# A change to a kernel

A Trainium2 kernel in raw Bass. Each change is traced through the code before it is run; then its result is given, and at the end why.

## The inputs

From the reference program:

~~~python
kernel_name = 'mk_decoder_postln_d1_seqx_r4_7d43ac'
~~~

The reference program's inputs, by name, type and shape:

~~~text
x: float32 [32, 256, 256]
ctx_1024: float32 [32, 256, 256]
mask_BxSxS2_bf0: bool [32, 256, 256]
L0_attn_lmlg: float32 [256]
L0_attn_theta: float32 [256]
L0_attn_last_conv_init: float32 [256]
L0_xattn_Wq: float32 [256, 256]
L0_xattn_bq: float32 [256]
L0_xattn_Wk: float32 [256, 256]
L0_xattn_bk: float32 [256]
L0_xattn_Wv: float32 [256, 256]
L0_xattn_bv: float32 [256]
L0_xattn_ln_g: float32 [256]
L0_xattn_ln_b: float32 [256]
L0_ffn_scale: float32 [256]
L0_ffn_centroids: float32 [8, 256]
L0_ffn_up_w: float32 [8, 256, 1024]
L0_ffn_down_w: float32 [8, 512, 256]
~~~

## The kernel

This version passes the check below. Parts that the changes do not touch are left out, as marked.

~~~python
import numpy as np
import concourse.bass as bass
from concourse import mybir
from contextlib import ExitStack
F32 = mybir.dt.float32
F32R = mybir.dt.float32r
BF16 = mybir.dt.bfloat16
U32 = mybir.dt.uint32
I32 = mybir.dt.int32
ALU = mybir.AluOpType
ACT = mybir.ActivationFunctionType
AX = mybir.AxisListType
P = 128
SEQ, TOK, C = 32, 256, 256
NCH = C // P
NTC = TOK // P
H = 16
DH = C // H
HPC = H // NCH
E, HID = 8, 512
# ... lines 21 to 32 left out
BIAS = 18
# ... lines 34 to 39 left out
STACK = 3 * DH
AUG = STACK + 1
# ... lines 42 to 45 left out
class Item:
    def __init__(self, i, k):
        self.i, self.k = i, k
        self.runtime = not isinstance(i, int)
    def __add__(self, d):
        return Item(self.i, self.k + d)
    def __sub__(self, d):
        return Item(self.i, self.k - d)
    def mod(self, m):
        return self.k % m
    def times(self, c, j=0):
        return self.i * (UNROLL * c) + (self.k * c + j) if self.runtime else self.k * c + j
    def uses(self, m):
        return self.i * (UNROLL // m) + (self.k // m + 1) if self.runtime else self.k // m + 1
    def edge(self):
        return not 5 <= self.k < SEQ - 3
    def within(self, lo, hi):
        return self.runtime or lo <= self.k < hi
def build(nc, x, ctx_in, lmlg, theta, last_conv, Wq, bq, Wk, bk, Wv, bv, ln_g, ln_b, ffn_scale, centroids, up_w, down_w, out):
    stack = ExitStack()
    with stack:
        def sb(name, shape, dt=F32):
            return stack.enter_context(nc.sbuf_tensor(name, shape, dt))
        def bank(name, scope=stack):
            return scope.enter_context(nc.psum_tensor(name, [P, 512], F32))
        def sem(name):
            return stack.enter_context(nc.semaphore(name))
        q_dram = nc.dram_tensor("q_pieces", (2, NCH, 2, P, TOK), F32)
        k_dram = nc.dram_tensor("k_pieces", (2, NCH, 2, P, TOK), F32)
# ... lines 75 to 90 left out
        def sb1(name, shape, dt=F32):
            return phase1.enter_context(nc.sbuf_tensor(name, shape, dt))
# ... lines 93 to 95 left out
        ct = sb1("ct", [P, 2, NTC, C])
        x1T = sb1("x1T", [P, NCH, TOK])
        ctT = sb1("ctT", [P, NCH, TOK])
        q32 = sb1("q32", [P, NCH, TOK])
        k32 = sb1("k32", [P, NCH, TOK])
        q_hi = sb1("q_hi", [P, NCH, TOK], F32R)
        q_lo = sb1("q_lo", [P, NCH, TOK], F32R)
        k_hi = sb1("k_hi", [P, NCH, TOK], F32R)
        k_lo = sb1("k_lo", [P, NCH, TOK], F32R)
        wq_sb = sb1("wq_sb", [P, NCH, C])
        wk_sb = sb1("wk_sb", [P, NCH, C])
        wv_sb = sb1("wv_sb", [P, NCH, C])
        u = sb1("u", [P, NTC, C])
        VW = DH + 1
        probs = sb1("probs", [P, 8, NTC, TOK])
        v_aug = sb1("v_aug", [P, 4, NTC, H * VW + 32 - VW])
        q_st = sb1("q_st", [P, H, TOK], F32R)
        k_st = sb1("k_st", [P, H, TOK], F32R)
        x1 = sb1("x1", [P, 4, NTC, C])
        qn = sb1("qn", [P, 4, NTC, C])
        oT = sb1("oT", [P, H // 4, TOK])
# ... lines 117 to 124 left out
        bv_cut = sb1("bv_cut", [P, NTC * C], BF16)
# ... lines 126 to 134 left out
        ones_bf = sb1("ones_bf", [P, P], BF16)
        before = sb1("before", [P, P], BF16)
# ... lines 137 to 140 left out
        neg_max = sb1("neg_max_sb", [P, 2, NTC, H])
# ... lines 142 to 147 left out
        rden = sb1("rden", [P, NTC, H])
# ... lines 149 to 169 left out
        M_ps = [bank(n, phase1) for n in ("M0", "M1", "M2")]
        phase1.close()
        def sb2(name, shape, dt=F32):
            return stack.enter_context(nc.sbuf_tensor(name, shape, dt))
        up_hi = sb2("up_hi", [P, E * UPW], F32R)
        sb2("beside_v", [P, 4 * NTC * (H * VW + 32 - VW) - 3 * UPW + 8 * NTC * TOK])
# ... lines 176 to 179 left out
        names = """angles_in past_in params fill setup_pool setup_dve setup_act setup_pe pads ups ident_ok
            x_in0 x_in1 ctx_in0 ctx_in1 conv u_ok ln1 rstd1 x1_ok x1T_pe x1T_ok ctT_pe ctT_ok
            q_pe q_ok k_pe k_ok q_cut k_cut v_pe v_ok q_out0 q_out1 k_out0 k_out1 stack0 stack1 s_pe max_ok
            negT neg_ok neg_out neg_in0 neg_in1 t_pe exp_ok pv o_ev x_pe o_ok qn_pe qn_ok oq_ok lnx rstdx
# ... lines 184 to 186 left out
        x_in, ctx_in_s, q_out, k_out, stack_in = ([s[a + "0"], s[a + "1"]] for a in ("x_in", "ctx_in", "q_out", "k_out", "stack"))
        neg_in, scat = [s["neg_in0"], s["neg_in1"]], [s["scat0"], s["scat1"]]
        def wait(eng, name, item, per=1, j=None):
            if not item.runtime and item.k >= SEQ:
                item, j = Item(0, SEQ - 1), per
            wait_value(eng, name, item.times(per, per if j is None else j))
# ... lines 193 to 200 left out
        def wait_ring(eng, sm, item, ring, per):
            if not item.runtime:
                while item.k >= SEQ:
                    item = item - ring
            wait_value(eng, sm, item.uses(ring) * per)
# ... lines 206 to 208 left out
        def steps(eng, body):
            for n in range(-2, SEQ + 3):
                body(Item(0, n))
        def active(item):
            return item.within(0, SEQ)
# ... lines 214 to 217 left out
        def experts():
# ... lines 219 to 255 left out
            def wait(eng, name, item, per=1, j=None):
                wait_value(eng, name, item.times(per, per if j is None else j))
            def wait_ring(eng, sm, item, ring, per):
                wait_value(eng, sm, item.uses(ring) * per)
            def steps(eng, body):
                lead = 4
                loops = (NTILES - 2 - lead) // UNROLL
                for n in range(-2, lead):
                    body(Item(0, n))
                with eng.Fori(0, loops) as i:
                    for k in range(UNROLL):
                        body(Item(i, lead + k))
                for n in range(lead + UNROLL * loops, NTILES + 2):
                    body(Item(0, n))
            def active(item):
                return item.within(0, NTILES)
# ... lines 272 to 276 left out
            def sync(sp):
                sp.wait_ge(s["t_pe"], H * SEQ)
# ... lines 279 to 313 left out
            def scalar(act):
                a_ = nc.scalar
                a_.activation(gate[0:1, 0:1], neg_half[0:1, :], ACT.Silu)
                tails(act, 1)
                def step(t):
                    m, n = t - 1, t + 1
                    if active(m):
                        wait(act, "gT_pe", m)
                        wait(act, "y_pe", m - 2)
                        a_.activation(gT[:, m.mod(2)], GT_ps[:, :], ACT.Copy).then_inc(z["gT_ok"], 1)
                    if active(t):
                        wait(act, "g_pe", t)
                        wait(act, "gated_ok", m)
                        a_.activation(gate[:, :], G_ps[:, :], ACT.Silu).then_inc(z["gate_ok"], 1)
                    if active(n):
                        wait(act, "xsT_pe", n)
                        wait(act, "a_pe", n - 2)
                        a_.activation(xsT[:, n.mod(2), 0], XT_ps[:, 0:NCH * P], ACT.Copy).then_inc(z["xsT_hi"], 1)
                steps(act, step)
            def tensor(pe):
                t_ = nc.tensor
# ... lines 335 to 338 left out
                def up(ps, xT, off):
                    terms = [(w, src, c) for c in range(NCH) for w, src in ((0, up_hi), (0, up_sb), (1, up_hi))]
                    for k, (w, src, c) in enumerate(terms):
                        last = t_.matmul(ps[:, :], xT[:, w, c * P:(c + 1) * P], src[:, bass.ds(off + c * 2 * HID, HID)],
                                         start=(k == 0), stop=(k == len(terms) - 1))
                    return last
                def step(t):
                    m, n = t - 1, t + 1
                    if active(m):
                        wait(pe, "gated_ok", m)
                        wait(pe, "gT_ok", m - 1)
                        for c in range(HCH):
                            last = t_.transpose(GT_ps[:, c * P:(c + 1) * P], gated[:, c * P:(c + 1) * P], ident[:, :])
                        last.then_inc(z["gT_pe"], 1)
# ... lines 353 to 357 left out
                    if active(n):
                        wait(pe, "xs_ok", n)
                        wait(pe, "xsT_lo", t)
                        for c in range(NCH):
                            last = t_.transpose(XT_ps[:, c * P:(c + 1) * P], xs[:, c * P:(c + 1) * P], ident[:, :])
                        last.then_inc(z["xsT_pe"], 1)
# ... lines 364 to 366 left out
                    if active(m):
# ... lines 368 to 370 left out
                        for c in range(HCH):
                            last = t_.matmul(Y_ps[:, 0:C], gT[:, m.mod(2), c * P:(c + 1) * P], dn_sb[:, bass.ds(off + c * C, C)],
                                             start=(c == 0), stop=(c == HCH - 1))
                        last.then_inc(z["y_pe"], 1)
                steps(pe, step)
            def vector(dve):
# ... lines 377 to 403 left out
                def step(t):
# ... lines 405 to 418 left out
                    nn = t + 2
                    if active(nn):
                        wait_ring(dve, tile_in[nn.mod(RING)], nn, RING, 16)
                        wait(dve, "xsT_pe", n)
                        v.scalar_tensor_tensor(xs[:, :], xr[:, nn.mod(RING), 0:C], xr[:, nn.mod(RING), C:C + 1], scale_bc[:, :],
# ... lines 424 to 439 left out
        with nc.Block() as block:
            @block.sync
            def _(sp):
# ... lines 443 to 448 left out
                def load_context(item):
                    if not active(item):
                        return
                    p = item.mod(2)
                    wait(sp, "ctT_pe", item - 2)
                    sp.dma_start(ct[:, p], c_v[:, bass.ds(item.times(NTC), NTC), :]).then_inc(ctx_in_s[p], 16)
                def write_neg(item, half):
# ... lines 456 to 458 left out
                    wait(sp, "neg_ok", item, 2, half + 1)
                    wait(sp, neg_in[half], item - 2, 16)
                    sp.dma_start(m_dram[p, half], nm_row[:, :].bitcast(F32)).then_inc(s["neg_out"], 16)
                def read_neg(item, half):
# ... lines 463 to 465 left out
                    wait(sp, "neg_out", item, 32, 16 * half + 16)
                    sp.dma_start(q_st[64 * p + STACK:64 * p + AUG, half * HPC:(half + 1) * HPC, :].bitcast(F32),
                                 m_dram[p, half:half + 1]).then_inc(neg_in[half], 16)
                def write_piece(item, dram, w, piece, out):
                    if active(item):
                        sp.dma_start(dram[item.mod(2), :, w].rearrange("o p t -> p o t"), piece[:, :, :].bitcast(F32))\
                            .then_inc(out[item.mod(2)], 16)
                def read_stack(item, half, st, dram, out, once, twice):
# ... lines 474 to 478 left out
                    wait(sp, "t_pe", item - 2, H, HPC * (half + 1))
                    hs = slice(half * HPC, (half + 1) * HPC)
                    pieces = dram[p, half].rearrange("w (c h) t -> (w c) h t", h=HPC)
                    sp.dma_start(st[b + once:b + once + DH, hs, :].bitcast(F32), pieces[0:DH]).then_inc(stack_in[half], 16)
                    sp.dma_start(st[b + twice:b + twice + 2 * DH, hs, :].bitcast(F32), pieces).then_inc(stack_in[half], 16)
                def read_q(item, half):
                    read_stack(item, half, q_st, q_dram, q_out, 0, DH)
                def read_k(item, half):
                    if item.k == 0:
                        sp.wait_ge(s["fill"], 2)
                    read_stack(item, half, k_st, k_dram, k_out, 2 * DH, 0)
                for dst, src in ((lm_t, lmlg), (th_t, theta)):
                    sp.dma_start(dst, bcast(src)).then_inc(s["angles_in"], 16)
                for c in range(NTC):
# ... lines 493 to 498 stand in the diff
                    sp.dma_start(dst[:, :], src.rearrange("(o p) -> p o", p=P), allow_slow_non_contiguous=True).then_inc(s["params"], 16)
                for dst, src in ((g_bc[:, :], ln_g), (b_bc[:, :], ln_b), (scale_bc[:, :], ffn_scale)):
# ... lines 501 to 532 stand in the diff
                    if t.k in UP_STEPS:
                        ups(UP_STEPS.index(t.k))
                steps(sp, step)
                sync2(sp)
            @block.gpsimd
            def _(pool):
                g = nc.gpsimd
                g.memset(ones_bf[:, :], 1.0).then_inc(s["setup_pool"], 1)
                g.memset(ident[:, :], 0.0).then_inc(s["ident_ok"], 1)
# ... lines 542 to 554 left out
                g.memset(bv_cut[:, :], 0.0).then_inc(s["setup_pool"], 1)
# ... lines 556 to 566 left out
                pool.wait_ge(s["setup_dve"], 11)
# ... lines 568 to 632 left out
                def cut(item, src, hi, lo, ready, done, out):
                    if not active(item):
                        return
                    wait(pool, ready, item, 4)
                    wait_ring(pool, out[(item - 1).mod(2)], item - 1, 2, 32)
                    g.tensor_tensor(lo[:, :, :], src, hi[:, :, :].bitcast(F32), ALU.subtract).then_inc(s[done], 1)
                def step(t):
# ... lines 640 to 645 left out
                    if active(a):
                        wait(pool, "x1_ok", a, 2)
                        wait(pool, "x1T_pe", a)
                        g.tensor_tensor(x1[:, a.mod(4)], x1[:, a.mod(4)], b_bc[:, :].unsqueeze(1).to_broadcast([P, NTC, C]),
                                        ALU.add).then_inc(s["x1b_ok"], 1)
                    if n.k > 0:
                        cut(n, q32[:, :, :], q_hi, q_lo, "q_ok", "q_cut", q_out)
                    offset(b)
                    conv_real(t + 3)
# ... lines 655 to 662 stand in the diff
                        p = b.mod(2)
                        wait(pool, "slot_ok", b, SLOT)
                        wait(pool, "id_ok", b)
                        wait(pool, "rms", b, 4)
                        for c in range(NTC):
                            g.indirect_dma_start(out=buckets[:, :], out_offset=bass.IndirectOffsetOnAxis(ap=slot[:, p, c:c + 1], axis=0),
                                                 in_=row[:, p, c, :], in_offset=None, bounds_check=PAD - 1,
                                                 oob_is_err=False).then_inc(scat[p], 16)
                    conv_input(t + 3)
# ... lines 672 to 676 left out
            def _(act):
                a_ = nc.scalar
                act.wait_ge(s["setup_pool"], 1)
                a_.activation(v_aug[:, :, :, :].rearrange("p r k w -> p (r k w)"),
                              ones_bf[:, 0:1].to_broadcast([P, 4 * NTC * (H * VW + 32 - VW)]), ACT.Copy).then_inc(s["fill"], 1)
                act.wait_ge(s["angles_in"], 2 * 16)
                a_.activation(lm_t, lm_t, ACT.Exp).then_inc(s["setup_act"], 1)
                act.wait_ge(s["setup_act"], 1)
                a_.activation(decay_re, lm_t, ACT.Exp, scale=-1.0).then_inc(s["setup_act"], 1)
                act.wait_ge(s["setup_dve"], 8)
                a_.activation(trig[:, 0], angle, ACT.Sin).then_inc(s["setup_act"], 1)
                a_.activation(trig[:, 1], angle2, ACT.Sin).then_inc(s["setup_act"], 1)
                a_.activation(k_st[:, :, :].rearrange("p h t -> p (h t)"),
                              ones_bf[:, 0:1].to_broadcast([P, H * TOK]), ACT.Copy).then_inc(s["fill"], 1)
                def neg_round(item, half, b):
                    wait(act, "negT", item, 2, half + 1)
                    wait_value(act, "neg_out", item.times(32, 16 * half))
                    a_.activation(nm_row[:, :], M_ps[b][0:HPC, 0:TOK], ACT.Copy).then_inc(s["neg_ok"], 1)
                def upper(e):
                    if e == 0:
# ... lines 697 to 699 left out
                        act.wait_ge(s["k_cut"], SEQ)
                        act.wait_ge(s["x1_ok"], 2 * SEQ)
                        for half in range(2):
                            act.wait_ge(stack_in[half], 64 * SEQ)
                    if e == HI_EARLY:
                        act.wait_ge(s["pv"], 4 * SEQ)
                    at = slice(e * UPW, (e + 1) * UPW)
                    a_.activation(up_hi[:, at], up_sb[:, at].bitcast(F32), ACT.Copy).then_inc(z["up_hi"], 1)
                def copy_sums(item, pair):
                    wait(act, "pv", item, 4, 2 * pair + 2)
# ... lines 710 to 715 stand in the diff
                    wait(act, "t_pe", prv, H, h + 1)
                    if h % 4 == 0:
                        used = prv.times(4, h // 4 - 1) if h >= 8 else (prv - 1).times(4, h // 4 + 3)
                        wait_value(act, "pv", used)
# ... lines 720 to 726 stand in the diff
                            exponentials(prv, h + 1)
                        if h == 0:
                            if active(n):
                                wait(act, "x1T_pe", n)
                                wait(act, "q_pe", n - 1, 2)
                                a_.activation(x1T[:, :, :].rearrange("p o t -> p (o t)"), M_ps[0][:, :], ACT.Copy).then_inc(s["x1T_ok"], 1)
                        if h == 14 and active(n):
# ... lines 734 to 743 stand in the diff
                            neg_round(t, 0, 0)
                        if h == 2 and active(a):
                            copy_sums(a, 1)
                        if h == 3:
                            if active(n):
                                wait(act, "q_pe", n, 2)
                                wait(act, "qn_pe", n - 1)
                                wait_ring(act, q_out[(n - 1).mod(2)], n - 1, 2, 32)
                                for dst in (q_hi, q32):
# ... lines 753 to 762 stand in the diff
                                                  bias=bk_sb[:, c:c + 1]).then_inc(s["k_ok"], 1)
                        if h == 3 and active(b):
# ... lines 765 to 775 stand in the diff
                            wait(act, "offset", b - 1)
                            for c in range(NTC):
                                if c:
                                    wait(act, "nx_ok", b, 2, 1)
                                a_.activation(junk[:, :], xw[:, c], ACT.Square, scale=row[:, b.mod(2), c, C:C + 1],
                                              accum_out=nx[:, c:c + 1]).then_inc(s["nx_ok"], 1)
                        if h == 11 and active(prv):
                            copy_sums(prv, 0)
# ... lines 784 to 788 left out
            def _(pe):
                t_ = nc.tensor
                pe.wait_ge(s["ident_ok"], 2)
                def centroid_flip():
                    wait(pe, "qn_ok", Item(0, 0))
                    for c in range(NCH):
                        last = t_.transpose(M_ps[2][:, c * E:(c + 1) * E], cent[:, c * P:(c + 1) * P], ident[0:E, 0:E])
                    last.then_inc(s["setup_pe"], 1)
                def centroid_norms():
                    pe.wait_ge(s["setup_dve"], CENT_SQ)
                    for c in range(NCH):
                        last = t_.matmul(M_ps[2][:, 64:64 + E], ones_r[:, :].bitcast(F32), cent_sq[:, c, :], start=(c == 0), stop=(c == NCH - 1))
                    last.then_inc(s["setup_pe"], 1)
                def flip(dst, src):
                    for oc in range(NCH):
                        for tc in range(NTC):
                            last = t_.transpose(dst[:, oc * TOK + tc * P:oc * TOK + (tc + 1) * P], src[:, tc, oc * P:(oc + 1) * P], ident[:, :])
                    return last
                def neg_flip(item, half, b):
                    wait(pe, "max_ok", item, H, HPC * (half + 1))
                    for c in range(NTC):
                        last = t_.transpose(M_ps[b][0:HPC, c * P:(c + 1) * P], neg_max[:, item.mod(2), c, half * HPC:(half + 1) * HPC], ident[:, :])
                    last.then_inc(s["negT"], 1)
                def weighted_sum(item, grp):
                    wait(pe, "exp_ok", item, H, 4 * grp + 4)
                    if grp == 0:
                        wait(pe, "v_ok", item)
                    wait_value(pe, "o_ev", item.times(2, grp // 2))
                    for kc in range(NTC):
                        for j in range(4):
                            h = 4 * grp + j
                            last = t_.matmul(O_ps[32 * j:32 * j + 32, (grp % 2) * TOK:(grp % 2 + 1) * TOK],
                                             v_aug[:, item.mod(4), kc, h * VW:h * VW + 32], probs[:, h % 8, kc, :],
                                             start=(kc == 0), stop=(kc == NTC - 1))
                    last.then_inc(s["pv"], 1)
                def project(dst, w, xT, oc):
                    for ic in range(NCH):
# ... lines 826 to 831 stand in the diff
                    if h % HPC == 0:
                        wait(pe, stack_in[h // HPC], cur, 64)
                    wait_value(pe, "max_ok", cur.times(H, h - 1))
                    base = 64 * cur.mod(2)
                    for c in range(NTC):
                        last = t_.matmul(S_ps[h % 2][:, c * TOK:(c + 1) * TOK], q_st[base:base + STACK, h, c * P:(c + 1) * P],
                                         k_st[base:base + STACK, h, :], start=True, stop=True)
                    last.then_inc(s["s_pe"], 1)
                def transposed_scores(prv, h):
                    if not active(prv):
                        return
                    if h % HPC == 0:
                        wait(pe, neg_in[h // HPC], prv, 16)
                    wait_value(pe, "exp_ok", prv.times(H, h - 1))
                    base = 64 * prv.mod(2)
                    for c in range(NTC):
                        last = t_.matmul(T_ps[h % 2][:, c * TOK:(c + 1) * TOK], k_st[base:base + AUG, h, c * P:(c + 1) * P],
# ... lines 849 to 855 stand in the diff
                                scores(cur, head)
# ... lines 857 to 863 stand in the diff
                                wait(pe, "qn_ok", t)
# ... lines 865 to 871 stand in the diff
                            centroid_flip()
                        if h == 9 and cur.k == 0:
                            centroid_norms()
                        if h in (2, 3) and active(n):
                            wait(pe, "x1T_ok", n)
                            project(M_ps[0], wq_sb, x1T, h - 2).then_inc(s["q_pe"], 1)
                        if h == 3 and active(b):
                            wait(pe, "x2_ok", b, 2)
                            wait(pe, "neg_ok", prv, 2)
                            if t.edge():
                                wait(pe, "slot_ok", b - 1, SLOT)
                            flip(M_ps[2], row[:, b.mod(2)]).then_inc(s["xnT_pe"], 1)
                        if h in (4, 5) and active(a):
# ... lines 885 to 898 stand in the diff
                            last.then_inc(s["x_pe"], 1)
                        if h == 5 and active(b):
                            wait(pe, "xnT_ok", b)
                            for c in range(NTC):
                                for oc in range(NCH):
                                    last = t_.matmul(M_ps[2][:, c * E:(c + 1) * E], xnT[:, oc, c * P:(c + 1) * P], centT[:, oc, :],
                                                     start=(oc == 0), stop=(oc == NCH - 1))
# ... lines 906 to 915 stand in the diff
                        if h == 10:
                            if active(b):
                                wait(pe, "pick", b, PICK)
                                r0, r1, tot = 64, 64 + E, 64 + 2 * E
                                t_.matmul(M_ps[2][:, r0:r0 + E], before[:, :], onehot_bf[:, 0, :], start=True, stop=True)
                                t_.matmul(M_ps[2][:, r1:r1 + E], before[:, :], onehot_bf[:, 1, :], start=True, stop=False)
                                t_.matmul(M_ps[2][:, r1:r1 + E], ones_bf[:, :], onehot_bf[:, 0, :], start=False, stop=True)
                                t_.matmul(M_ps[2][:, tot:tot + E], ones_bf[:, :], onehot_bf[:, 0, :], start=True, stop=False)
                                t_.matmul(M_ps[2][:, tot:tot + E], ones_bf[:, :], onehot_bf[:, 1, :], start=False, stop=True)\
                                    .then_inc(s["rank_pe"], 1)
                        if h == 9:
                            if active(cur):
# ... lines 928 to 948 stand in the diff
                                pe.wait_ge(s["setup_dve"], SETUP_DVE)
                            wait(pe, "q_ok", n, 4)
                            if t.edge():
                                wait(pe, "neg_ok", prv, 2)
                                wait(pe, "qn_ok", t)
                            for c in range(NTC):
                                for oc in range(NCH):
                                    last = t_.transpose(M_ps[2][:, c * C + oc * P:c * C + (oc + 1) * P],
                                                        q32[:, oc, c * P:(c + 1) * P], ident[:, :])
# ... lines 958 to 971 stand in the diff
            def _(dve):
                v = nc.vector
                done = [0]
                def setup(ins):
                    done[0] += 1
                    ins.then_inc(s["setup_dve"], 1)
                    dve.wait_ge(s["setup_dve"], done[0])
                dve.wait_ge(s["angles_in"], 2 * 16)
# ... lines 980 to 1007 left out
                def bias_pieces():
                    dve.wait_ge(s["params"], PARAMS * 16)
                    for k in range(3):
                        at = slice(32 * k, 32 * k + 1)
                        setup(v.tensor_copy(bv_cut[at, :].rearrange("p (c d) -> p c d", c=NTC), bv_bc[at, :].unsqueeze(1).to_broadcast([1, NTC, C])))
# ... lines 1013 to 1015 left out
                    assert done[0] == BIAS
                def centroids_scaled():
                    dve.wait_ge(s["setup_pe"], 1)
                    ctv = centT[:, :, :].rearrange("p o e -> p (o e)")
                    setup(v.tensor_scalar(ctv, M_ps[2][:, 0:NCH * E], -2.0, None, ALU.mult))
                    setup(v.scalar_tensor_tensor(cent_sq[:, :, :].rearrange("p o e -> p (o e)"), ctv, 0.25, ctv, ALU.mult, ALU.mult))
                    assert done[0] == CENT_SQ
                    for o_ in range(NCH):
                        setup(v.tensor_scalar(centT[:, o_], centT[:, o_], scale_col[:, o_:o_ + 1], None, ALU.mult))
                def centroids_squared():
                    dve.wait_ge(s["setup_pe"], 2)
                    setup(v.tensor_copy(cent_norm[:, :], M_ps[2][:, 64:64 + E]))
                    assert done[0] == SETUP_DVE
# ... lines 1029 to 1034 stand in the diff
                    for c in range(NTC):
                        v.bn_stats(st[:, c], src[:, c]).then_inc(s[name], 1)
                def moments(item, st, mv, name):
                    wait(dve, name, item, 4, 2)
                    dve.sem_inc(s["dve_waits"], 1)
                    for c in range(NTC):
                        v.bn_aggr(mv[:, c], st[:, c]).then_inc(s[name], 1)
                def maxima(cur, h):
                    if not active(cur):
                        return
                    wait(dve, "s_pe", cur, H, h + 1)
                    if h == 0:
                        wait(dve, "negT", cur - 2, 2)
                    v.tensor_reduce(neg_max[:, cur.mod(2), :, h], S_ps[h % 2][:, :].rearrange("p (c t) -> p c t", c=NTC),
                                    AX.X, ALU.max, negate=True).then_inc(s["max_ok"], 1)
                def step(t):
                    cur, prv, nn, a, b = t, t - 1, t + 2, t - 2, t - 3
                    if t.k == -2:
                        first_state()
                    for h in range(H):
                        if h % 2 == 0:
                            maxima(cur, h)
                            maxima(cur, h + 1)
# ... lines 1058 to 1064 left out
                        if h == 3 and active(nn):
                            wait(dve, "x1_ok", nn - 1, 2)
                            wait(dve, "conv", nn, 5)
                            wait_ring(dve, x_in[nn.mod(2)], nn, 2, 16)
                            v.scalar_tensor_tensor(u[:, :, :], state[:, 0], 1.0, xt[:, nn.mod(2)], ALU.add, ALU.mult).then_inc(s["u_ok"], 1)
                        if h == 4 and active(nn):
                            wait(dve, "u_ok", nn)
                            wait(dve, "rstd1", nn - 1, 2)
                            stats(nn, u, st1, "ln1")
                        if h == 5:
                            if active(a):
                                divide(a, 0, 0)
                            if active(nn):
                                moments(nn, st1, mv1, "ln1")
# ... lines 1079 to 1123 left out
                                for c in range(NTC):
                                    wait(dve, "y_ok", a, 4, c + 1)
                                    v.scalar_tensor_tensor(y2[:, c], y1[:, c], rsx[:, 1, c:c + 1], x1[:, a.mod(4), c],
                                                           ALU.mult, ALU.add).then_inc(s["y_ok"], 1)
                        if h == 13 and active(nn):
                            wait(dve, "rstd1", nn, 2)
                            wait(dve, "y_ok", nn - 4, 4)
                            for c in range(NTC):
                                v.tensor_scalar(x1[:, nn.mod(4), c], u[:, c], mv1[:, c, 0:1], rs1[:, 1, c:c + 1],
# ... lines 1133 to 1138 stand in the diff
                            centroids_scaled()
                        if h == 11 and t.k == 0:
                            centroids_squared()
                        if h == 13 and active(a):
                            wait(dve, "y_ok", a, 4)
                            stats(a, y2, st2, "ln2")
                        if h == 14 and active(a):
                            moments(a, st2, mv2, "ln2")
                        for e in LO_AT.get((t.k, h), ()):
# ... lines 1148 to 1152 left out
                def divide(a, c, stage):
                    src = M_ps[1 - c][:, :].rearrange("p (h w) -> p h w", w=32)
                    if stage == 0:
                        wait(dve, "x_pe", a, 2, c + 1)
                        v.reciprocal(rden[:, c], src[:, :, DH]).then_inc(s["o_ok"], 1)
                    else:
                        wait(dve, "o_ok", a, 4, 2 * c + 1)
                        v.tensor_tensor(o[:, c].rearrange("p (h w) -> p h w", w=DH), src[:, :, 0:DH],
                                        rden[:, c].unsqueeze(2).to_broadcast([P, H, DH]), ALU.mult).then_inc(s["o_ok"], 1)
                def add_queries(a, c):
                    if c == 0:
                        wait(dve, "qn_ok", a)
                    wait(dve, "o_ok", a, 4, 2 * c + 2)
# ... lines 1166 to 1173 left out
                def pick(b, stage):
                    ch = choice[:, :].unsqueeze(2).to_broadcast([P, NTC, E])
                    if stage == 0:
# ... lines 1177 to 1179 left out
                        for c in range(NTC):
                            v.scalar_tensor_tensor(dist[:, 1, c], M_ps[2][:, c * E:(c + 1) * E], row[:, b.mod(2), c, C:C + 1], dist[:, 0, c],
# ... lines 1182 to 1198 left out
                def slots(b, stage):
                    if stage == 0:
                        wait(dve, "rank_pe", b)
                        wait(dve, "slot_ok", b - 1, SLOT)
                        v.tensor_tensor(place[:, 0], M_ps[2][:, 64:64 + NTC * E].rearrange("p (c e) -> p c e", c=NTC),
                                        filled[:, :].unsqueeze(1).to_broadcast([P, NTC, E]), ALU.add).then_inc(s["slot_ok"], 1)
                    if stage == 1:
                        wait(dve, "slot_ok", b, SLOT, 2)
                        wait(dve, "pick", b, PICK)
                        v.tensor_tensor(filled[:, :], filled[:, :], M_ps[2][:, 64 + NTC * E:64 + (NTC + 1) * E], ALU.add).then_inc(s["slot_ok"], 1)
# ... lines 1209 to 1223 left out
def kernel(**inputs):
# ... lines 1225 to 1228 left out
    for name in _INS:
        a = np.asarray(inputs[name])
        if name in _BY_CHANNEL:
            lead = a.shape[:-1]
            a = a.reshape(*lead, NCH, HPC, DH).swapaxes(-1, -2).reshape(*lead, C)
# ... lines 1234 to 1240 left out
~~~

## The check

Each version is built for the chip and then run in the instruction-level simulator with its race detector on. The run must end, and the outputs must be finite and agree with the reference within bounds. A version can fail by a data race, a semaphore race, a deadlock, NaN or inf, wrong values, a read of memory that it has not written, or a refusal by the build. The simulator fills memory that was never written with NaN and refuses most reads of bytes that still belong to an earlier tile.

## Change 1, to the kernel above

~~~diff
--- before.py
+++ after.py
@@ -493,6 +493,7 @@
                     sp.dma_start(state[:, 0, c, :], bcast(last_conv)).then_inc(s["past_in"], 16)
                 load_x(Item(0, 0))
                 load_context(Item(0, 0))
+                load_context(Item(0, 1))
                 for dst, src in ((wq_sb, Wq), (wk_sb, Wk), (wv_sb, Wv)):
                     sp.dma_start(dst[:, :, :], src.rearrange("(o p) c -> p o c", p=P)).then_inc(s["params"], 16)
                 for dst, src in ((bq_sb, bq), (bk_sb, bk), (scale_col, ffn_scale)):
@@ -501,32 +502,37 @@
                     sp.dma_start(dst, bcast(src)).then_inc(s["params"], 16)
                 sp.dma_start(bv_bc, bcast(bv)).then_inc(s["params"], 16)
                 sp.dma_start(cent, centroids).then_inc(s["params"], 16)
+                def write_keys(item):
+                    if active(item):
+                        wait(sp, "k_ok", item, 4, 2)
+                    write_piece(item, k_dram, 0, k_hi, k_out)
+                    if active(item):
+                        wait(sp, "k_cut", item)
+                    write_piece(item, k_dram, 1, k_lo, k_out)
                 def ups(e):
                     dst = up_sb[:, e * UPW:(e + 1) * UPW].bitcast(F32).rearrange("p (o n) -> p o n", o=NCH)
                     sp.dma_start(dst, up_w[e].rearrange("(o p) n -> p o n", p=P)).then_inc(s["ups"], 16)
                 def step(t):
-                    nxt = t + 1
+                    nxt, kv = t + 1, t + 2
                     load_x(t + 3)
-                    load_context(t + 3)
+                    load_context(t + 4)
                     write_neg(t - 1, 1)
                     read_neg(t - 1, 1)
+                    if t.k == -2:
+                        write_keys(kv)
                     if active(nxt):
                         for half in range(2):
                             wait(sp, stack_in[half], nxt - 2, 64)
                         wait(sp, "q_ok", nxt, 4, 2)
                     write_piece(nxt, q_dram, 0, q_hi, q_out)
+                    read_k(nxt, 0)
                     if active(nxt):
                         wait(sp, "q_cut", nxt)
                     write_piece(nxt, q_dram, 1, q_lo, q_out)
                     read_q(nxt, 0)
-                    if active(nxt):
-                        wait(sp, "k_ok", nxt, 4, 2)
-                    write_piece(nxt, k_dram, 0, k_hi, k_out)
-                    if active(nxt):
-                        wait(sp, "k_cut", nxt)
-                    write_piece(nxt, k_dram, 1, k_lo, k_out)
+                    if t.k > -2:
+                        write_keys(kv)
                     write_neg(t, 0)
-                    read_k(nxt, 0)
                     read_neg(t, 0)
                     read_q(nxt, 1)
                     read_k(nxt, 1)
@@ -655,8 +661,8 @@
                     if not first:
                         rstd(t + 2, "ln1", 4, mv1, rs1, "rstd1")
                     conv_imag(t + 3, 0)
-                    if n.k > 0:
-                        cut(n, k32[:, :, :], k_hi, k_lo, "k_ok", "k_cut", k_out)
+                    if n.k + 1 > 0:
+                        cut(n + 1, k32[:, :, :], k_hi, k_lo, "k_ok", "k_cut", k_out)
                     conv_imag(t + 3, 1)
                     rstd(a, "lnx", 4, mvx, rsx, "rstdx")
                     if active(b):
@@ -710,6 +716,19 @@
                     if pair == 0:
                         wait(act, "x_pe", item - 1, 2)
                     a_.activation(oT[:, 2 * pair:2 * pair + 2, :].rearrange("p g t -> p (g t)"), O_ps[:, :], ACT.Copy).then_inc(s["o_ev"], 1)
+                def copy_context(item):
+                    if not active(item):
+                        return
+                    wait(act, "ctT_pe", item)
+                    wait(act, "v_pe", item - 1, 2)
+                    a_.activation(ctT[:, :, :].rearrange("p o t -> p (o t)"), M_ps[0][:, :], ACT.Copy).then_inc(s["ctT_ok"], 1)
+                def copy_values(item):
+                    if not active(item):
+                        return
+                    wait(act, "v_pe", item, 2)
+                    wait(act, "pv", item - 4, 4)
+                    a_.activation(v_aug[:, item.mod(4), :, 0:H * VW].rearrange("p k (h w) -> p k h w", w=VW)[:, :, :, 0:DH],
+                                  M_ps[1][:, :].rearrange("p (k h w) -> p k h w", k=NTC, w=DH), ACT.Relu).then_inc(s["v_ok"], 1)
                 def exponentials(prv, h):
                     if not active(prv):
                         return
@@ -720,7 +739,7 @@
                     a_.activation(probs[:, h % 8].rearrange("p k t -> p (k t)"), T_ps[h % 2][:, :], ACT.Exp,
                                   scale=DH ** -0.5).then_inc(s["exp_ok"], 1)
                 def step(t):
-                    prv, n, a, b = t - 1, t + 1, t - 2, t - 3
+                    prv, n, kv, a, b = t - 1, t + 1, t + 2, t - 2, t - 3
                     for h in range(H):
                         if h % 2 == 0:
                             exponentials(prv, h)
@@ -734,10 +753,11 @@
                             wait(act, "qn_pe", n)
                             wait(act, "oq_ok", n - 4, 2)
                             a_.activation(qn[:, n.mod(4)].rearrange("p c d -> p (c d)"), M_ps[2][:, :], ACT.Copy).then_inc(s["qn_ok"], 1)
-                        if h == 15 and active(n + 1):
-                            wait(act, "ctT_pe", n + 1)
-                            wait(act, "v_pe", n, 2)
-                            a_.activation(ctT[:, :, :].rearrange("p o t -> p (o t)"), M_ps[0][:, :], ACT.Copy).then_inc(s["ctT_ok"], 1)
+                        if h == 15 and t.k != -2:
+                            copy_context(kv + 1)
+                        if h == 4 and t.k == -1:
+                            copy_values(kv - 1)
+                            copy_context(kv)
                         if h == 1 and active(prv):
                             neg_round(prv, 1, 2)
                         if h == 9 and active(t):
@@ -753,10 +773,10 @@
                                     for c in range(NCH):
                                         a_.activation(dst[:, c], M_ps[0][:, c * TOK:(c + 1) * TOK], ACT.Relu,
                                                       bias=bq_sb[:, c:c + 1]).then_inc(s["q_ok"], 1)
-                        if h == 7 and active(n):
-                            wait(act, "k_pe", n, 2)
-                            wait(act, "k_cut", n - 1)
-                            wait_ring(act, k_out[(n - 1).mod(2)], n - 1, 2, 32)
+                        if h == 7 and active(kv):
+                            wait(act, "k_pe", kv, 2)
+                            wait(act, "k_cut", kv - 1)
+                            wait_ring(act, k_out[(kv - 1).mod(2)], kv - 1, 2, 32)
                             for dst in (k_hi, k32):
                                 for c in range(NCH):
                                     a_.activation(dst[:, c], M_ps[1][:, c * TOK:(c + 1) * TOK], ACT.Relu,
@@ -765,11 +785,8 @@
                             wait(act, "xnT_pe", b)
                             wait(act, "dist_pe", b - 1)
                             a_.activation(xnT[:, :, :].rearrange("p o t -> p (o t)"), M_ps[2][:, :], ACT.Copy).then_inc(s["xnT_ok"], 1)
-                        if h == 13 and active(n):
-                            wait(act, "v_pe", n, 2)
-                            wait(act, "pv", n - 4, 4)
-                            a_.activation(v_aug[:, n.mod(4), :, 0:H * VW].rearrange("p k (h w) -> p k h w", w=VW)[:, :, :, 0:DH],
-                                          M_ps[1][:, :].rearrange("p (k h w) -> p k h w", k=NTC, w=DH), ACT.Relu).then_inc(s["v_ok"], 1)
+                        if h == 13 and t.k != -2:
+                            copy_values(kv)
                         if h == 4 and active(b):
                             wait(act, "xw_ok", b)
                             wait(act, "rms", b, 4)
@@ -826,6 +843,29 @@
                         last = t_.matmul(dst[:, oc * TOK:(oc + 1) * TOK], w[:, ic, oc * P:(oc + 1) * P], xT[:, ic, :],
                                          start=(ic == 0), stop=(ic == NCH - 1))
                     return last
+                def values(item, c):
+                    if not active(item):
+                        return
+                    wait(pe, "k_ok", item, 4)
+                    if (item - 2).edge():
+                        wait(pe, "o_ok", item - 4, 4, 2)
+                    if c == 0:
+                        if item.k == 0:
+                            pe.wait_ge(s["setup_dve"], BIAS)
+                        t_.matmul(M_ps[1][:, :], ones_bf[:, :], bv_cut[:, :], start=True, stop=False)
+                    for ic in range(NCH):
+                        last = t_.matmul(M_ps[1][:, c * C:(c + 1) * C], ctT[:, ic, c * P:(c + 1) * P], wv_sb[:, ic, :],
+                                         start=False, stop=(c == NTC - 1 and ic == NCH - 1))
+                    last.then_inc(s["v_pe"], 1)
+                def flip_context(item):
+                    if not active(item):
+                        return
+                    wait_ring(pe, ctx_in_s[item.mod(2)], item, 2, 16)
+                    wait(pe, "neg_ok", item - 3, 2, 1)
+                    if (item - 3).edge():
+                        wait(pe, "q_ok", item - 2, 4)
+                        wait(pe, "o_ok", item - 5, 4)
+                    flip(M_ps[0], ct[:, item.mod(2)]).then_inc(s["ctT_pe"], 1)
                 def scores(cur, h):
                     if not active(cur):
                         return
@@ -849,7 +889,7 @@
                                          q_st[base:base + AUG, h, :], start=True, stop=True)
                     last.then_inc(s["t_pe"], 1)
                 def step(t):
-                    cur, prv, n, a, b = t, t - 1, t + 1, t - 2, t - 3
+                    cur, prv, n, kv, a, b = t, t - 1, t + 1, t + 2, t - 2, t - 3
                     for h in range(H):
                         if h % 2 == 0:
                             for head in (h, h + 1):
@@ -857,7 +897,7 @@
                                 transposed_scores(prv, head)
                         if h == 0 and active(n):
                             wait(pe, "x1_ok", n, 2)
-                            wait(pe, "ctT_ok", n)
+                            wait(pe, "ctT_ok", kv if t.k > -1 else Item(0, 0))
                             flip(M_ps[0], x1[:, n.mod(4)]).then_inc(s["x1T_pe"], 1)
                         if h == 1:
                             if active(prv):
@@ -865,7 +905,7 @@
                                 neg_flip(prv, 1, 2)
                             if active(a):
                                 weighted_sum(a, 3)
-                        if h == 2 and n.k == 0:
+                        if h == 2 and kv.k == 0:
                             pe.wait_ge(s["params"], PARAMS * 16)
                             pe.wait_ge(s["setup_pool"], 12)
                         if h == 3 and cur.k == 0:
@@ -885,14 +925,14 @@
                             c = h - 4
                             wait(pe, "o_ev", a, 2)
                             if c == 0:
-                                wait(pe, "v_ok", t)
+                                wait(pe, "v_ok", n)
                                 if t.edge():
-                                    wait(pe, "k_ok", t, 4)
+                                    wait(pe, "k_ok", n, 4)
                                     wait(pe, "o_ok", b, 4, 2)
                             else:
                                 wait(pe, "q_ok", n, 4)
                                 if t.edge():
-                                    wait(pe, "ctT_ok", n)
+                                    wait(pe, "ctT_ok", kv)
                                     wait(pe, "neg_ok", prv, 2, 1)
                             for g4 in range(H // 4):
                                 last = t_.transpose(M_ps[1 - c][:, g4 * P:(g4 + 1) * P], oT[:, g4, c * P:(c + 1) * P], ident[:, :])
@@ -906,10 +946,14 @@
                             last.then_inc(s["dist_pe"], 1)
                         if h == 8 and active(prv):
                             weighted_sum(prv, 0)
-                        if h in (6, 7) and active(n):
-                            wait(pe, "ctT_ok", n)
+                        if h == 4 and t.k == -1:
+                            for half in range(NTC):
+                                values(kv - 1, half)
+                            flip_context(kv)
+                        if h in (6, 7) and active(kv):
+                            wait(pe, "ctT_ok", kv)
                             wait(pe, "o_ok", a, 4, 2)
-                            wait(pe, "v_ok", t)
+                            wait(pe, "v_ok", kv - 1)
                             project(M_ps[1], wk_sb, ctT, h - 6).then_inc(s["k_pe"], 1)
                         if h == 10 and active(prv):
                             weighted_sum(prv, 1)
@@ -928,21 +972,10 @@
                                 wait(pe, "o_ok", a, 4)
                                 if t.edge():
                                     wait(pe, "q_ok", n, 4)
-                                    wait(pe, "ctT_ok", n)
+                                    wait(pe, "ctT_ok", kv)
                                 neg_flip(cur, 0, 0)
-                        if h in (11, 12) and active(n):
-                            c = h - 11
-                            wait(pe, "k_ok", n, 4)
-                            if t.edge():
-                                wait(pe, "o_ok", a, 4, 2)
-                            if c == 0:
-                                if n.k == 0:
-                                    pe.wait_ge(s["setup_dve"], BIAS)
-                                t_.matmul(M_ps[1][:, :], ones_bf[:, :], bv_cut[:, :], start=True, stop=False)
-                            for ic in range(NCH):
-                                last = t_.matmul(M_ps[1][:, c * C:(c + 1) * C], ctT[:, ic, c * P:(c + 1) * P], wv_sb[:, ic, :],
-                                                 start=False, stop=(c == NTC - 1 and ic == NCH - 1))
-                            last.then_inc(s["v_pe"], 1)
+                        if h in (11, 12) and t.k != -2:
+                            values(kv, h - 11)
                         if h == 14 and active(n):
                             wait(pe, "slot_ok", b, SLOT, 3)
                             if n.k == 1:
@@ -958,14 +991,8 @@
                             last.then_inc(s["qn_pe"], 1)
                         if h == 13 and active(prv):
                             weighted_sum(prv, 2)
-                        if h == 15 and active(n + 1):
-                            nn = n + 1
-                            wait_ring(pe, ctx_in_s[nn.mod(2)], nn, 2, 16)
-                            wait(pe, "neg_ok", cur, 2, 1)
-                            if t.edge():
-                                wait(pe, "q_ok", n, 4)
-                                wait(pe, "o_ok", a, 4)
-                            flip(M_ps[0], ct[:, nn.mod(2)]).then_inc(s["ctT_pe"], 1)
+                        if h == 15 and t.k != -2:
+                            flip_context(kv + 1)
                 steps(pe, step)
                 tensor2(pe)
             @block.vector
@@ -1029,6 +1056,7 @@
                 def first_cuts():
                     wait(dve, "q_ok", Item(0, 0), 4)
                     v.tensor_tensor(q_lo[:, :, :], q32[:, :, :], q_hi[:, :, :].bitcast(F32), ALU.subtract).then_inc(s["q_cut"], 1)
+                def first_key_cut():
                     wait(dve, "k_ok", Item(0, 0), 4)
                     v.tensor_tensor(k_lo[:, :, :], k32[:, :, :], k_hi[:, :, :].bitcast(F32), ALU.subtract).then_inc(s["k_cut"], 1)
                 def stats(item, src, st, name):
@@ -1133,6 +1161,8 @@
                                                 ALU.subtract, ALU.mult).then_inc(s["x1_ok"], 1)
                         if h == 14 and t.k == -2:
                             bias_pieces()
+                        if h == 15 and t.k == -2:
+                            first_key_cut()
                         if h == 1 and t.k == -1:
                             first_cuts()
                         if h == 5 and t.k == 0:
~~~

### Trace

1. The diff, in order.
   - SP prologue: adds `load_context(Item(0, 1))`, into `ct[:, 1]`, counted on `ctx_in_s[1]`.
   - SP step: new `write_keys` for `kv = t + 2`; context loads move to `t + 4`; `read_k(nxt, 0)` moves up. Touches `k_dram`, `k_out`, `stack_in`.
   - Pool: the key cut moves from `n` to `n + 1` (`k_lo`, `k_cut`).
   - Act helpers: `copy_context` (M_ps[0] to `ctT`, `ctT_ok`) and `copy_values` (M_ps[1] to `v_aug`, `v_ok`).
   - Act step: `copy_context(kv + 1)` at h 15 and `copy_values(kv)` at h 13, both unless `t.k == -2`; a special pair at h 4 of `t.k == -1`; the key copy at h 7 is for `kv`.
   - PE helpers: `values` (M_ps[1], `v_pe`) and `flip_context` (M_ps[0], `ctT_pe`).
   - PE step: key projection for `kv` at h 6 and 7; values for `kv` at h 11 and 12; `flip_context(kv + 1)` at h 15; a special group at h 4 of `t.k == -1`; wait indices raised by one.
   - DVE: `first_cuts` is split; `first_key_cut` goes to h 15 of `t.k == -2`.

2. Context loads. The prologue brings items 0 and 1; step -2 calls `load_context(t + 4)`, item 2, and step -1 item 3. Item 2 goes to slot 0 after `wait(sp, "ctT_pe", item - 2)`, that is `ctT_pe` at 1 or more. The slot is therefore reused only after item 0 has been transposed. Nothing is overwritten early, but the SP queue at step -2 now depends on the transpose of context 0.

3. Which instruction transposes context 0? In the earlier code it was `if h == 15 and active(n + 1)`: at t = -2, n + 1 = 0, so item 0 was flipped at the end of step -2. That block is removed. The new call sites of `flip_context` are two:
   - `if h == 15 and t.k != -2: flip_context(kv + 1)`. At t = -2 it is skipped. At t = -1, kv = 1, so it takes item 2. At t = 0, item 3.
   - `if h == 4 and t.k == -1: ... flip_context(kv)`. Here kv = 1, so it takes item 1.
   
   Over the first trips the items flipped are 1, 2, 3 and so on. Item 0 has no call. `steps` runs `range(-2, SEQ + 3)`, so no step -3 exists in which kv + 1 would be 0.

4. Could a prologue or another line on PE do it? The PE function begins with `pe.wait_ge(s["ident_ok"], 2)` and then definitions. At h 2, `kv.k == 0` selects step -2, but its body holds only `pe.wait_ge(s["params"], PARAMS * 16)` and `pe.wait_ge(s["setup_pool"], 12)`. The PE step body is printed whole between listing and diff; its other `flip` calls take `x1` and `row`. No other increment of `ctT_pe` stands in it.

5. The Act side, for the same item. `copy_context` is called with kv + 1 at h 15 when `t.k != -2` (items 2, 3, ...) and with kv = 1 at h 4 of step -1. Item 0 again has no call. The former h 15 copy at t = -2, which made `ctT_ok` equal 1, is gone.

6. Who needs it first? PE at t = -2, h = 6: `if h in (6, 7) and active(kv)` with kv = 0 is active, so `wait(pe, "ctT_ok", kv)` asks for `ctT_ok >= 1` (`times(1, 1)` with k = 0). Before this point PE has emitted no scores, flips or projections, since cur = -2 and n = -1 are inactive. PE therefore reaches this wait and stands there unless Act raises `ctT_ok`.

7. Can Act raise it? At t = -2, h = 7, Act meets `active(kv)` and `wait(act, "k_pe", kv, 2)`: `k_pe >= 2`. Those two increments come from the projections behind PE's wait. Even if Act got past, its first `ctT_ok` increment is in `copy_context(Item 1)` at step -1, behind `wait(act, "ctT_pe", item)`, which is `ctT_pe >= 2`; PE's first `ctT_pe` increment is in step -1 too. The cycle is closed: PE waits on Act's `ctT_ok`, Act on PE's `k_pe`.

8. The others follow. SP at step -2 waits on `ctT_pe >= 1` in `load_context(Item 2)`. DVE at h 15 of step -2 waits on `k_ok >= 4` in `first_key_cut`. No engine outside the cycle increments `ctT_ok`, `ctT_pe` or `k_pe`. The helper `wait_value` is left out, but a positive threshold on a counter at zero has to block for the passing version to be synchronised at all.

9. `k_dram` slots, later on. `write_keys(kv)` at step t fills slot t % 2, which `read_k(t, 1)` read. SP's printed wait covers `stack_in[half]` for `nxt - 2`, that is t - 1. Is the read of half 0 ordered? PE's head 0 waits `stack_in[0]` for t before `k_pe` for kv, so it is. For half 1 PE waits only at head 8, after h 7, and the printed lines show no other wait on that read's completion. The Trainium skill's DMA page says nothing orders transfers across the 16 engines except a completion semaphore. Lines 474 to 478 of `read_stack` are left out, so this stays a possible data race, in a part the run never reaches.

10. `read_k(nxt, 0)` moved up: its data for item 0 is written at step -2 by the early `write_keys`, and reuse of `k_st` is held by `wait(sp, "t_pe", item - 2, H, HPC * (half + 1))`. PE's head 0 wait on `stack_in[0]` for cur precedes that count, so the next item's increments cannot meet it. This move closes.

11. The two findings rank clearly. The missing start of context 0 stops PE and Act in step -2 on every schedule; the `k_dram` question arises only from item 2's keys onward, after that point. The forecast is a deadlock: PE at `ctT_ok >= 1`, Act at `k_pe >= 2`, before any scores are computed.

Verdict before the run: it deadlocks (chance of passing: 3 in 100).

### Result

The version deadlocked.

~~~text
DeadlockException: Deadlock detected!
simulate(): machine quiescent with 36 timeline(s) still parked — deadlock:
  core 0 I-15346: parked on SemWait { wait: SyncWait { sync_type: semaphore, id: 158, ant_name: Some("k_ok"), wait_mode: sem_ge_imm, wait_value: Some(4), wait_reg: None }, receive_overhead_ns: 7 }
  core 0 I-1747: parked on SemWait { wait: SyncWait { sync_type: semaphore, id: 148, ant_name: Some("ln1"), wait_mode: sem_ge_imm, wait_value: Some(8), wait_reg: None }, receive_overhead_ns: 35 }
  core 0 I-3771: parked on SemWait { wait: SyncWait { sync_type: semaphore, id: 157, ant_name: Some("k_pe"), wait_mode: sem_ge_imm, wait_value: Some(2), wait_reg: None }, receive_overhead_ns: 8 }
[cut]
~~~

## Trying a fix

Steps 3 to 7 found this. `k_pe >= 2` is Act's key copy, `k_ok >= 4` DVE's `first_key_cut`, `ln1 >= 8` likely Pool; PE's line is cut. Item 0 needs its flip and copy before h 6; `M_ps[0]` needs `q_ok`, and step 9's slot `stack_in[1]`.

~~~diff
--- before.py
+++ after.py
@@ -505,4 +505,5 @@
                 def write_keys(item):
                     if active(item):
+                        wait(sp, stack_in[1], item - 2, 64)
                         wait(sp, "k_ok", item, 4, 2)
                     write_piece(item, k_dram, 0, k_hi, k_out)
@@ -756,5 +757,5 @@
                         if h == 15 and t.k != -2:
                             copy_context(kv + 1)
-                        if h == 4 and t.k == -1:
+                        if h == 4 and t.k < 0:
                             copy_values(kv - 1)
                             copy_context(kv)
@@ -947,7 +948,8 @@
                         if h == 8 and active(prv):
                             weighted_sum(prv, 0)
-                        if h == 4 and t.k == -1:
+                        if h == 4 and t.k < 0:
                             for half in range(NTC):
                                 values(kv - 1, half)
+                            wait(pe, "q_ok", kv - 1, 4)
                             flip_context(kv)
                         if h in (6, 7) and active(kv):
~~~

At step -2 the h 4 calls now flip and copy item 0; values of item -1 are inactive. At step -1 `q_ok >= 4` keeps `flip_context` of item 1 off `M_ps[0]` until Act has read the queries. `stack_in[1]` orders reuse of `k_dram`, and its later increments are issued after that wait. Act reaches `q_ok` at h 3, so no new cycle appears. Left-out waits and memory overlaps remain the risk. Chance of passing: 82 in 100.

The patched version passed the check.

The run confirms that the startup cycle is gone; it is no chip run. The patch cures the deadlock and keeps the earlier keys. The `q_ok` and `stack_in[1]` waits rest on the code. The latter also waits for half 1's query reads. Naming Pool for `ln1` guessed at left-out lines of `rstd`.

## Why change 1 failed

The rule is from the code: a `wait_ge` needs increments up to its count that do not lie behind it. Before the change, `active(n + 1)` at h 15 of step -2 flipped and copied item 0 ahead of the key projection. A chip would hang too: the Trainium skill's page on debugging hangs lists unsatisfiable semaphore waits as a cause. No chip run is shown.

The trace in hindsight. The forecast was right; steps 3 to 7 decided it.

Step 2 reads `ctT_pe` at 1 as the transpose of item 0. With item 0's call gone, the first increment in the code is that of item 1's flip, so the count would not show it.

Step 10 is false for item 1: "precedes that count" fails, because the `t_pe` threshold for item - 2 = -1 is -16 + 8 = -8 and never binds. What orders it is `wait(sp, "q_ok", nxt, 4, 2)`, met only after PE's head 0 of item 0.

Step 9 left a race open, since lines of `read_stack` are left out. Before the change the printed `stack_in` wait for `nxt - 2` covered the reads of the slot being written; with keys one item further ahead it falls one item short. The patched version adds the wait for half 1, so its pass does not tell whether a left-out wait already covered it. Step 8 assumed how the left-out `wait_value` acts.

The trace did not test `flip_context` of item 1: its own `q_ok` threshold is -4 + 4 = 0, so no printed wait kept that flip off the queries of item 0, which Act still has to copy from `M_ps[0]`. The patched version's `wait(pe, "q_ok", kv - 1, 4)` does; it is a separate repair and not part of the deadlock.

To carry over. When a software-pipelined stage moves to another step, list the items each call site handles in the first and last trips, and check that every item that is waited for still has a producer that does not lie behind that wait.
